# A change to a kernel

A Trainium2 kernel in raw Bass. Each change is traced through the code before it is run; then its result is given, and at the end why.

## The inputs

From the reference program:

~~~python
kernel_name = 'mk_gnn_resnorm_d4_gnn_r16_6fe312'
~~~

The reference program's inputs, by name, type and shape:

~~~text
x: float32 [6250, 128]
src: int32 [106250]
dst: int32 [106250]
edge_attr_64: float32 [106250, 64]
L0_gnn_W1: float32 [128, 128]
L0_gnn_b1: float32 [128]
L0_gnn_W2: float32 [128, 128]
L0_gnn_b2: float32 [128]
L1_gnn_W1: float32 [128, 128]
L1_gnn_b1: float32 [128]
L1_gnn_W2: float32 [128, 128]
L1_gnn_b2: float32 [128]
L1_gnn_W3: float32 [128, 128]
L1_gnn_b3: float32 [128]
L1_gnn_W4: float32 [128, 128]
L1_gnn_b4: float32 [128]
L2_gnn_Wn: float32 [128, 128]
L2_gnn_bn: float32 [128]
L2_gnn_We: float32 [64, 128]
L2_gnn_be: float32 [128]
L2_gnn_resid: float32 [1, 128]
L3_gnn_W_l0: float32 [128, 128]
L3_gnn_b_l0: float32 [128]
L3_gnn_W_r0: float32 [128, 128]
L3_gnn_W_l1: float32 [128, 128]
L3_gnn_b_l1: float32 [128]
L3_gnn_W_r1: float32 [128, 128]
~~~

## The kernel

This version passes the check below. Parts that the changes do not touch are left out, as marked.

~~~python
import concourse.bass as bass
from concourse import mybir
from contextlib import ExitStack
P = 128
def build(nc, a, out):
    fp32 = mybir.dt.float32
    i32 = mybir.dt.int32
    f16 = mybir.dt.float16
    ALU = mybir.AluOpType
    ACT = mybir.ActivationFunctionType
    AX = mybir.AxisListType.X
    ds = bass.ds
    N, D = a["x"].shape
    E, DE = a["edge_attr_64"].shape
    NB = -(-N // P)
    NP = NB * P
    NTAIL = N - (NB - 1) * P
    J = 17
    GE = P * J
    NG = -(-E // GE)
    PTAIL = (E - (NG - 1) * GE) // J
    assert PTAIL * J == E - (NG - 1) * GE
    NT = NG * J
    PADNODE = NP - 1
    QB = 7
    NQ = NB // QB
    QN = QB * P
    UN = QN // 2
    EPS = 1e-5
    FAR = 1.0e6
    NU = NP // UN
    UH = NU // 2
    SLOTS = 3 * P
    WIN = 256
    MARGIN = 64
    LAG = 2
    G0 = [next(g for g in range(NG + 1) if g == NG or (P * g - MARGIN) // UN >= s) for s in range(NU + 1)]
    G0[0] = 0
    DLO = [UN * u // P for u in range(NU)]
    CENTRE = 14
    RING = 4
    SR = 4
    Hd = nc.dram_tensor("h_rows", (NP, D), fp32).ap()
    Gd = nc.dram_tensor("sum_rows", (NP, D), fp32).ap()
    Ed = nc.dram_tensor("attr_rows", (NP, D), fp32).ap()
    dinv_d = nc.dram_tensor("dinv_vec", (NP,), fp32).ap()
    rc_d = nc.dram_tensor("rc_vec", (NP,), fp32).ap()
    cnt_d = nc.dram_tensor("cnt_vec", (NP,), fp32).ap()
    Td = nc.dram_tensor("edge_table", (NU * NB * SLOTS, 2), f16).ap()
    Ad = nc.dram_tensor("adjacency", (2, NB, P, UH * UN), f16).ap()
    PASSES = ["cnt", "attr"] + list(range(8))
    SELF = [0, 1, 2, 3, 4]
    with ExitStack() as ctx:
        def sb(name, shape, dt=fp32):
            return ctx.enter_context(nc.sbuf_tensor(name, shape, dt))
        def sem(name):
            return ctx.enter_context(nc.semaphore(name))
        XN = sb("XN", [P, NP])
        HN = sb("HN", [P, NP])
        HR = sb("HR", [P, NP])
        AGN = sb("AGN", [P, NP])
        AT = sb("AT", [P, NP])
        TB = sb("TB", [P, NP])
        RBW = sb("RBW", [P, NP + 2 * MARGIN])
        RB = RBW[:, MARGIN:MARGIN + NP]
        S5 = sb("S5", [P, UH * UN // 2])
        ST = sb("ST", [P, NB, 6])
        MV = sb("MV", [P, NB, 2])
        VE = sb("VE", [P, NB])
        SD = sb("SD", [P, NB])
        RS = sb("RS", [P, NB])
# ... lines 72 to 77 left out
        WR = AT[:, 0:6 * P].rearrange("p (k f) -> p k f", k=6)
        WT = sb("WT", [P, 6, P])
        WN = sb("WN", [P, 5, P])
        We2 = sb("We2", [P, P])
        BC = sb("BC", [P, 4])
        BR = sb("BR", [P, 7, P])
        CN = sb("CN", [P, NB])
# ... lines 85 to 89 left out
        SQ = sb("SQ", [P, NB])
# ... lines 91 to 96 left out
        HI = AGN[:, 0:NP // 2].bitcast(f16)
        LO = AGN[:, NP // 2:NP].bitcast(f16)
        MX = sb("MX", [P, NQ])
# ... lines 100 to 103 left out
        SC = sb("SC", [P, 9, 2])
        iot = sb("iot", [P, UN], f16)
        iok = sb("iok", [P, 2, NB], f16)
        Lt = sb("Lt", [P, P], f16)
        Uc = sb("Uc", [P, P], f16)
        I16 = sb("I16", [P, P], f16)
# ... lines 110 to 114 left out
        MXE = sb("MXE", [P, NG])
        NS = dstI[:, :].bitcast(fp32)
        sni = sb("sni", [P, 2, J], i32)
        nsv = sb("nsv", [P, 2, J])
        KEY, BASE, RK, CAP, PAYW, UU, SB = (HR[:, k * NT:(k + 1) * NT] for k in range(7))
        KEY16 = HR[:, 7 * NT:7 * NT + (NT + 1) // 2].bitcast(f16)[:, 0:NT]
        PAY = PAYW.bitcast(f16).rearrange("p (t c) -> p t c", c=2)
        off = [0]
        def carve(cols, shape=None, dt=f16):
            w = cols // (2 if dt == f16 else 1)
            v = TB[:, off[0]:off[0] + w]
            off[0] += w
            return v.bitcast(f16) if dt == f16 else (v.bitcast(dt) if dt != fp32 else v)
        OHK = [carve(4 * 2 * NB).rearrange("p (a c) -> p a c", a=4) for _ in range(2)]
        OHS = [carve(3 * P).rearrange("p (k c) -> p k c", k=3) for _ in range(3)]
        OHD = [[carve(UN) for _ in range(3)] for _ in range(3)]
        A16 = [[carve(UN) for _ in range(3)] for _ in range(2)]
        TAB = [carve(2 * SLOTS) for _ in range(2)]
        SLD = [carve(6 * NB, dt=fp32).rearrange("p (k n) -> p k n", n=NB) for _ in range(2)]
        S16 = [carve(3 * NB + 1)[:, 0:3 * NB].rearrange("p (k n) -> p k n", n=NB) for _ in range(2)]
        JK = [carve(2 * NB) for _ in range(4)]
        POS = [carve(4, dt=i32) for _ in range(SR)]
        PST = [carve(8).rearrange("p (a c) -> p a c", c=2) for _ in range(SR)]
        TI = HN[:, 0:NT].bitcast(i32)
        TF = HN[:, NT:2 * NT]
        TG = HN[:, 2 * NT:3 * NT]
        FILL = HN[:, 3 * NT:3 * NT + NU * NB * SLOTS // P].bitcast(f16)
        AE = [TB[:, k * J * DE:(k + 1) * J * DE] for k in range(2)]
        AHL = [HN[:, k * J * DE:(k + 1) * J * DE].bitcast(f16).rearrange("p (j f) -> p j f", j=J) for k in range(2)]
        OHW = [HN[:, (k + 1) * J * P:(k + 2) * J * P].bitcast(f16).rearrange("p (j f) -> p j f", j=J) for k in range(1)]
        OHW.append(TB[:, J * P:2 * J * P].bitcast(f16).rearrange("p (j f) -> p j f", j=J))
        PS = ctx.enter_context(nc.psum_tensor("PS", [P, 4096], fp32))
        RP = PS[:, 0:1024]
        BP = [PS[:, 512 * (2 + k):512 * (2 + k) + UN] for k in range(3)]
        AGG, CNT = PS[:, 2560:2560 + UN], PS[:, 3072:3072 + UN]
        TP = PS[:, 3584:4096].bitcast(f16)
        CH = PS[:, 3584:4096]
        WTP = PS[:, 2560:2560 + 6 * P]
        AGB = [PS[:, 512 * k:512 * k + UN] for k in range(UH)]
        X, Y, Z = PS[:, 0:1024], PS[:, 1024:2048], PS[:, 2048:3072]
        PB, PC = PS[:, 3072:3072 + P], PS[:, 3584:3584 + P]
# ... lines 156 to 194 left out
        s_oh, s_rp, s_rk = sem("key_hot"), sem("rank_counts"), sem("rank_read")
        s_pos, s_pay = sem("positions_staged"), sem("payload_staged")
        s_sct = [sem(f"edges_scattered_{r}") for r in range(SR)]
        s_tabl = [sem("table_loaded_0"), sem("table_loaded_1")]
        s_tt, s_sld = sem("table_turned"), sem("bucket_edges_ready")
        s_ohb, s_bm, s_ev8, s_spm = sem("edge_hot"), sem("block_counted"), sem("block_copied"), sem("block_used")
# ... lines 201 to 219 left out
        XU = {0: 0, 1: 7, 4: 14}
        YU = {p: 7 * p for p in range(8)}
        ZU = {4: 0, 5: 7, 6: 14}
        TU = {0: 0, 1: 7, 2: 14, 3: 21, 4: 28, 5: 35, 6: 42}
        LU = {0: 0, 4: 1, 5: 8, 7: 15}
        MEASURED = [0, 2, 3, 4, 5, 7]
        SMALL = [1, 6]
        EDGES = 8
        CU = {p: (k, (s_c1, s_c2, s_c3, s_c4)) for k, p in enumerate([0, 2, 3, 4, 5, 7])}
        CU[EDGES] = (0, (s_d1, s_d2, s_d3, s_d4))
        RES = {4: 1, 5: 2, 7: 3}
        EM = {1: (0, 17), 2: (17, 33), 3: (33, 49)}
        def agu(p):
            return 7 * p + (7 if p >= 4 else 0)
        def atu(p):
            return NU * p
        NGS = [G0[s + 1] - G0[s] for s in range(NU)]
        def scattered(s, r, it=None):
            n = 16 * sum(len(range(r, J, SR)) * NGS[x] for x in range(min(s, NU)))
            return n if it is None else n + (it - r) * (16 // SR) * NGS[s]
        def ahead(u):
            out_ = []
            for b in range(DLO[u], min(DLO[u] + 4, NB)):
                lo, hi = max(P * b, UN * u), min(P * b + P, UN * u + UN)
                if lo < hi:
                    out_.append((b, lo - P * b, lo - UN * u, hi - lo))
            return out_
        def bank(p, k):
            return (Y, Z if p < 2 else Y if p == 4 else X)[k]
        def in_turn(eng, body):
            with eng.Fori(0, NQ // 2) as i:
                for k in range(2):
                    body(2 * i + k, k)
            body(NQ - 1, 0)
        def ring(p):
            r = (TB if p == 5 else HR)[:, :].bitcast(f16)
            return [r[:, k * UH * UN:(k + 1) * UH * UN] for k in range(RING)] + [S5[:, :].bitcast(f16)]
        def iterations(eng, body):
            for r in range(SR):
                body(r, r)
            with eng.Fori(1, J // SR) as i:
                for r in range(SR):
                    body(SR * i + r, r)
            body(J - 1, 0)
        def builds(it):
            return 1 if isinstance(it, int) and it == 16 else 3
        def slots_of(it, a_):
            return 3 if isinstance(it, int) and 3 * it + a_ < 4 else 2
        def half_of(it):
            return it // 2 if isinstance(it, int) else None
        end = slice((NG - 1) * J, NT)
        block = ctx.enter_context(nc.Block())
        def tiles(eng, body):
            with eng.Fori(0, NG - 1) as g:
                with eng.Fori(0, J) as j:
                    body(g, j, g * J + j, P)
            with eng.Fori(0, J) as j:
                body(NG - 1, j, (NG - 1) * J + j, PTAIL)
        def rows(t):
            return t.rearrange("(b p) f -> p b f", p=P)
        def blk(t):
            return t[:, :].rearrange("p (b f) -> p b f", f=P)
        flags = {}
        def read_flag(eng, name):
            eng.wait_ge(s_flag, 1)
            flags[name] = eng.value_load(flag[0:1, 0:1], min_val=0, max_val=1)
        @block.sync
        def _(sp):
# ... lines 288 to 308 left out
            for s in range(NU + LAG):
                if 1 <= s <= NU:
# ... lines 311 to 313 left out
                    if u >= 2:
                        sp.wait_ge(s_tt, u - 1)
                    t = Td.rearrange("(u n r) c -> u n (r c)", u=NU, n=NB)[u]
                    for n0, sb0, n in ((0, DLO[u], NB - DLO[u]), (NB - DLO[u], 0, DLO[u])):
                        if n:
                            sp.dma_start(TAB[u % 2][n0:n0 + n, :], t[sb0:sb0 + n, :]).then_inc(s_tabl[u % 2], 16)
                u = s - LAG
                if u < 0:
                    continue
                def store(it, r):
                    b = r % 2
                    for a_ in range(builds(it)):
                        n = 3 * it + a_
                        sp.wait_ge(s_ev8, NB * u + n + 1)
                        k = (n + DLO[u]) % NB
                        sp.dma_start(Ad[u // UH][ds(k, 1) if not isinstance(k, int) else slice(k, k + 1), :,
                                                 (u % UH) * UN:(u % UH + 1) * UN].rearrange("o p c -> p (o c)"),
                                     A16[b][a_]).then_inc(s_aw[b][a_], 16)
                iterations(sp, store)
            for b in range(2):
                for a_ in range(3):
                    sp.wait_ge(s_aw[b][a_], 16 * NU * (9 if (b, a_) == (0, 0) else 8))
            read_flag(sp, "sp")
            def tables(p, h, g0):
                sp.dma_start(rows(Hd), h).then_inc(s_tab[p], 16)
                sp.dma_start(rows(Gd), g0).then_inc(s_tab[p], 16)
            flat = [P, NB, P]
            zero = zeros[:, :].unsqueeze(1).to_broadcast(flat)
            def attr_tile(g, j, t, n):
                sp.wait_ge(s_held, t + 1)
                size = GE if n == P else E - (NG - 1) * GE
                sp.dma_start(at[0:n, 0:DE], a["edge_attr_64"][ds(g * GE, size) if n == P else slice(g * GE, E), :]
                             .rearrange("(p j) f -> p j f", j=J)[:, ds(j, 1), :]).then_inc(s_attr, 16)
            def general(p):
                h = blk(XN if p in (0, 6) else HN)
                tables(p, h, h if p in SELF else zero)
                sp.wait_ge(s_sc[p], 16 * NT)
                sp.wait_ge(s_split, 7 * p + 7)
                if p == 4:
                    sp.dma_start(blk(AGN), rows(Ed)).then_inc(s_agn, 16)
                    sp.wait_ge(s_ax, agu(4))
                sp.dma_start(blk(AGN), rows(Gd)).then_inc(s_agn, 16)
                sp.wait_ge(s_agn, 16 * (p + 1 + (p >= 4)))
# ... lines 357 to 363 left out
            with sp.Else():
                sp.wait_ge(s_at, NU)
                sp.dma_start(cnt_d.rearrange("(o n) -> o n", o=1), RB[0:1, :]).then_inc(s_cv, 16)
                sp.sem_inc(s_cn, 16)
# ... lines 368 to 383 left out
            def blocks(p):
                slot = ring(p)
                for h in range(2):
                    n = 2 * (p - 1) + h
                    sp.wait_ge(s_af[RING], n + 1)
                    sp.dma_start(slot[RING], Ad[h][0]).then_inc(s_al[RING], 16)
                    with sp.Fori(0, (NB - 1) // RING) as i:
                        for m in range(RING):
                            sp.wait_ge(s_af[m], 12 * n + i + 1)
                            sp.dma_start(slot[m], Ad[h][ds(RING * i + 1 + m, 1), :, :].rearrange("o p c -> p (o c)")).then_inc(s_al[m], 16)
# ... lines 394 to 410 left out
        def _(pool):
# ... lines 412 to 439 left out
                def scatter(it, r):
                    n = 17 * s + it + 1
                    pool.wait_ge(s_pay, n)
                    pool.sem_inc(s_scrap, 1)
                    pool.wait_ge(s_pos, n)
                    pool.sem_inc(s_scrap, 1)
                    for a_ in range(NGS[s]):
                        g_.indirect_dma_start(out=Td[:, :], out_offset=bass.IndirectOffsetOnAxis(ap=POS[r][:, a_:a_ + 1], axis=0),
                                              in_=PST[r][:, a_, :], in_offset=None, bounds_check=NU * NB * SLOTS - 1,
                                              oob_is_err=False).then_inc(s_sct[r], 16)
# ... lines 450 to 481 left out
                def tile(g, j, t, n):
                    pool.wait_ge(s_stage, NT * PASSES.index(p) + t + 1)
                    pool.sem_inc(s_scrap, 1)
                    g_.indirect_dma_start(out=msg, out_offset=None, in_=Hd[:, :],
                                          in_offset=bass.IndirectOffsetOnAxis(ap=si[:, 0:1], axis=0)).then_inc(s_g[p], 16)
                    g_.indirect_dma_start(out=old, out_offset=None, in_=Gd[:, :],
                                          in_offset=bass.IndirectOffsetOnAxis(ap=di[:, 0:1], axis=0)).then_inc(s_old[p], 16)
                    pool.wait_ge(s_new, NT * PASSES.index(p) + t + 1)
                    pool.sem_inc(s_scrap, 1)
                    g_.indirect_dma_start(out=Gd[:, :], out_offset=bass.IndirectOffsetOnAxis(ap=xi[:, 0:1], axis=0),
                                          in_=new, in_offset=None, bounds_check=NP - 1,
                                          oob_is_err=False).then_inc(s_sc[p], 16)
# ... lines 494 to 496 left out
                def gather(g, k):
                    g_.tensor_copy(sni[:, k, :], srcI[:, ds(g * J, J)])
                    pool.drain()
                    for j in range(J):
                        g_.indirect_dma_start(out=nsv[:, k, j:j + 1], out_offset=None, in_=table,
                                              in_offset=bass.IndirectOffsetOnAxis(ap=sni[:, k, j:j + 1], axis=0)).then_inc(s_nsg[k], 16)
                def keep(g, k, uses):
                    pool.wait_ge(s_nsg[k], 16 * J * uses)
                    pool.sem_inc(s_scrap, 1)
                    g_.tensor_copy(NS[:, ds(g * J, J)], nsv[:, k, :]).then_inc(s_nsc, 1)
# ... lines 507 to 513 left out
            def residual_bias(k, n):
                pool.wait_ge(s_h, 7 * n)
                with pool.Fori(0, NQ) as q:
                    x = XN[:, ds(q * QN, QN)].rearrange("p (b f) -> p b f", f=P)
                    g_.tensor_tensor(x, x, BR[:, k, :].unsqueeze(1).to_broadcast([P, QB, P]), ALU.add)
                pool.drain().then_inc(s_res, 1)
            def residual_2():
                pool.wait_ge(s_h, 7 * 5)
                pool.wait_ge(s_zf, ZU[4] + 7)
                with pool.Fori(0, NQ) as q:
                    h = HR[:, ds(q * QN, QN)].rearrange("p (b f) -> p b f", f=P)
                    x = XN[:, ds(q * QN, QN)].rearrange("p (b f) -> p b f", f=P)
                    g_.tensor_tensor(h, h, BR[:, 6, :].unsqueeze(1).to_broadcast([P, QB, P]), ALU.add)
                    pool.drain()
                    g_.tensor_tensor(h, h, idg[:, ds(q * QB, QB)].unsqueeze(2).to_broadcast([P, QB, P]), ALU.mult)
                    pool.drain()
                    g_.tensor_tensor(x, x, h, ALU.add)
                pool.drain().then_inc(s_res, 1)
            def neighbour_rows():
                with pool.Fori(0, NQ) as q:
                    cols = ds(q * QN, QN)
                    pool.wait_ge(s_xfree, q + XU[4] + 2)
                    pool.sem_inc(s_scrap, 1)
                    g_.tensor_tensor(HN[:, cols].rearrange("p (b f) -> p b f", f=P), HR[:, cols].rearrange("p (b f) -> p b f", f=P),
                                     BR[:, 3, :].unsqueeze(1).to_broadcast([P, QB, P]), ALU.add).then_inc(s_row, 1)
            with pool.If(flags["pool"]):
                for p in PASSES:
# ... lines 541 to 548 left out
            with pool.Else():
# ... lines 550 to 552 left out
                def weighted(g, k, uses):
                    e3 = AE[k].rearrange("p (j f) -> p j f", j=J)
                    pool.wait_ge(s_ael[k], uses)
                    pool.sem_inc(s_scrap, 1)
                    g_.tensor_tensor(e3, e3, NS[:, ds(g * J, J)].unsqueeze(2).to_broadcast([P, J, DE]), ALU.mult).then_inc(s_aes, 1)
                at1 = [16 * ((NG + 1) // 2), 16 * (NG // 2)]
                weighted(0, 0, at1[0] + 16)
# ... lines 560 to 569 left out
        def _(dve):
            v = nc.vector
            def three(ap):
                return ap.rearrange("p (b f) -> p b f", f=P)
# ... lines 574 to 618 left out
            def low_half(p, q, source):
                cols = ds(q * QN, QN)
                dve.wait_ge(s_hi, q + 7 * p + 1)
                v.scalar_tensor_tensor(out=LO[:, cols], in0=source[:, cols], scalar=SC[:, p, 0:1], in1=HI[:, cols],
                                       op0=ALU.mult, op1=ALU.subtract).then_inc(s_split, 1)
            def split(p, source):
                dve.drain().then_inc(s_scale, 1)
                with dve.Fori(0, NQ) as q:
                    low_half(p, q, source)
            def prelude():
                dve.wait_ge(s_wt, 1)
                v.tensor_copy(WT[:, :, :].rearrange("p k f -> p (k f)"), WTP)
                dve.wait_ge(s_x, 32)
                for q in range(NQ):
                    v.tensor_reduce(MX[:, q:q + 1], XN[:, q * QN:(q + 1) * QN], axis=AX, op=ALU.max, apply_absolute_value=True)
                dve.drain()
                measure(0)
                split(0, XN)
            for s in range(NU + LAG):
# ... lines 638 to 640 left out
                def indicators(m, k_, part=None):
                    n = NB * u + m
                    ks = range(3 if isinstance(m, int) and m < 4 else 2)
                    if part is not None:
                        ks = ks[:1] if part == 0 else ks[1:]
                    if part == 1:
                        pass
                    elif isinstance(m, int) and m == 0:
                        if n:
                            dve.wait_ge(s_bm, n)
                    elif not (isinstance(n, int) and n <= 2):
                        dve.wait_ge(s_bm, n - 2)
                    if part != 1:
                        n_ = 3 if isinstance(m, int) and m < 4 else 2
                        v.tensor_tensor(OHS[k_][:, 0:n_, :], iot[:, 0:P].unsqueeze(1).to_broadcast([P, n_, P]),
                                        S16[u % 2][:, 0:n_, ds(m, 1)].to_broadcast([P, n_, P]), ALU.is_equal)
                    for k in ks:
                        last = v.tensor_scalar(OHD[k_][k], iot[:, :], SLD[u % 2][:, 2 * k + 1, ds(m, 1)], None, ALU.is_equal)
                    if part != 0:
                        last.then_inc(s_ohb, 1)
                def hot(it, b, ng):
                    v.tensor_tensor(OHK[b][:, 0:ng, :], iok[:, :, :].rearrange("p a c -> p (a c)").unsqueeze(1).to_broadcast([P, ng, 2 * NB]),
                                    KEY16.rearrange("p (g j) -> p g j", j=J)[:, G0[s]:G0[s] + ng, ds(it, 1)].to_broadcast([P, ng, 2 * NB]),
                                    ALU.is_equal).then_inc(s_oh, 1)
                def positions(it, r, ng):
                    dve.wait_ge(s_rk, G0[s] * J + (it + 1) * ng)
                    if s or not isinstance(it, int) or it >= SR:
                        dve.wait_ge(s_sct[r], scattered(s, r, it))
                        dve.sem_inc(s_scrap, 1)
                    cols = slice(G0[s], G0[s] + ng)
                    v.tensor_tensor(POS[r][:, 0:ng].unsqueeze(2),
                                    RK.rearrange("p (g j) -> p g j", j=J)[:, cols, ds(it, 1)],
                                    BASE.rearrange("p (g j) -> p g j", j=J)[:, cols, ds(it, 1)], ALU.add).then_inc(s_pos, 1)
                def step(it, r):
                    b = r % 2
                    ng = NGS[s] if s < NU else 0
                    nb = builds(it) if u >= 0 else 0
                    n0 = G0[min(s, NU)] * J + it * ng
                    for a_ in range(max(ng, nb)):
                        if nb == 3:
                            for m, part in ([[(1, None)], [(2, 0)], [(2, 1), (3, 0)], [(3, 1)]] if ng == 4 else
                                            [[(1, None)], [(2, None)], [(3, None)]])[a_]:
                                indicators(3 * it + m, m % 3, part)
                        if ng and a_ == ng - 1 and not (isinstance(it, int) and it == J - 1):
                            hot(it + 1, 1 - b, ng)
                        if a_ == 0 and ng and not (isinstance(it, int) and it == 0):
                            positions(it - 1, (r - 1) % SR, ng)
                        if a_ < ng:
                            dve.wait_ge(s_rp, n0 + a_ + 1)
                            t = ds((G0[s] + a_) * J + it, 1)
                            v.scalar_tensor_tensor(out=JK[a_].rearrange("p (a c) -> p a c", a=2), in0=iok[:, :, :], scalar=KEY[:, t],
                                                   in1=RP[:, 64 * s:64 * s + 128].rearrange("p (a c) -> p a c", a=2)[:, :, 0:NB],
                                                   op0=ALU.is_equal, op1=ALU.mult, accum_out=RK[:, t]).then_inc(s_rk, 1)
                    if ng and isinstance(it, int) and it == J - 1:
                        positions(it, r, ng)
                if u >= 0:
                    dve.wait_ge(s_sld, u + 1)
                    indicators(0, 0)
                if s < NU:
                    hot(0, 0, NGS[s])
                iterations(dve, step)
            dve.wait_ge(s_f1, 1)
            v.tensor_reduce(fl[:, 0:1], RK, axis=AX, op=ALU.max).then_inc(s_f1, 1)
            dve.wait_ge(s_f2, 1)
            v.tensor_scalar(flag[:, :], CH[:, 0:1], 0.5, None, ALU.is_gt).then_inc(s_flag, 1)
            read_flag(dve, "dve")
# ... lines 707 to 735 left out
            def general_sums(p, done, n):
                with dve.Fori(0, NQ) as q:
                    dve.wait_ge(s_ax, agu(p) + q + 1)
                    cols = ds(q * QN, QN)
                    if p in (1, 2, 3, 6, 7):
                        v.tensor_tensor(AT[:, cols], X[:, 0:QN], RB[:, cols], ALU.mult).then_inc(done, n)
                    else:
                        v.tensor_copy(AT[:, cols], X[:, 0:QN]).then_inc(done, n)
                    dve.drain().then_inc(s_axf, 1)
# ... lines 745 to 757 left out
            with dve.If(flags["dve"]):
                v.tensor_copy(blk(HN), dinv[:, :].unsqueeze(2).to_broadcast([P, NB, P])).then_inc(s_deg, 1)
                dve.sem_inc(s_held, 1)
                general("attr")
                general(0)
                general_sums(0, s_at0, 1)
            def row(k):
                return BR[:, k, :].unsqueeze(1).to_broadcast([P, QB, P])
            def of(t, q):
                return t[:, ds(q * QB, QB)].unsqueeze(2).to_broadcast([P, QB, P])
            def statistics(q, at_=None):
                dve.drain()
                for b in range(QB):
                    st = ST[:, b, :] if at_ == 0 else ST[:, ds(q * QB + b, 1), :].rearrange("p o c -> p (o c)")
                    v.bn_stats(st, HN[:, ds(q * QN + b * P, P)])
            def deviations(blocks, n):
                dve.drain()
                for b in range(blocks):
                    v.bn_aggr(MV[:, b, :], ST[:, b, :])
                dve.drain()
                v.tensor_scalar(VE[:, 0:blocks], MV[:, 0:blocks, 1], EPS, None, ALU.add).then_inc(s_var, 1)
                dve.wait_ge(s_sd, n)
                v.reciprocal(RS[:, 0:blocks], SD[:, 0:blocks])
                dve.drain()
            def normalise(q, at_=None):
                for b in range(QB):
                    cols = ds(q * QN + b * P, P)
                    m, r = (MV[:, b, 0:1], RS[:, b:b + 1]) if at_ == 0 else (MV[:, ds(q * QB + b, 1), 0], RS[:, ds(q * QB + b, 1)])
                    last = v.tensor_scalar(XN[:, cols], HN[:, cols], m, r, ALU.subtract, ALU.mult)
                return last
            def biggest(q):
                v.tensor_reduce(MX[:, ds(q, 1)], HN[:, ds(q * QN, QN)], axis=AX, op=ALU.max, apply_absolute_value=True)
# ... lines 790 to 824 left out
                    def finish(q):
                        cols = ds(q * QN, QN)
                        normalise(q)
                        dve.drain()
                        v.tensor_tensor(three(HN[:, cols]), three(XN[:, cols]), of(dinv, q), ALU.mult).then_inc(s_h, 1)
# ... lines 830 to 850 left out
            def fast_sums(p, h):
                dve.wait_ge(s_agg, 2 * (p - 1) + h + 1)
                for k in range(UH):
                    cols = slice((UH * h + k) * UN, (UH * h + k + 1) * UN)
                    if p in (1, 2, 3, 6, 7):
                        v.scalar_tensor_tensor(out=AT[:, cols], in0=AGB[k], scalar=SC[:, p, 1:2], in1=RB[:, cols],
                                               op0=ALU.mult, op1=ALU.mult).then_inc(s_at, 1)
                    else:
                        v.tensor_scalar(AT[:, cols], AGB[k], SC[:, p, 1:2], None, ALU.mult).then_inc(s_at, 1)
            def edge_measure(g0, g1):
                def group(g, k, uses):
                    dve.wait_ge(s_ael[k], 16 * uses)
                    v.tensor_reduce(MXE[:, ds(g, 1)], AE[k], axis=AX, op=ALU.max, apply_absolute_value=True).then_inc(s_aem, 1)
                pairs = (g1 - g0) // 2
                with dve.Fori(0, pairs) as i:
                    for m in range(2):
                        group(2 * i + g0 + m, (g0 + m) % 2, i + (g0 + m) // 2 + 1)
                for g in range(g0 + 2 * pairs, g1):
                    group(g, g % 2, g // 2 + 1)
            def edge_sums():
# ... lines 871 to 876 left out
                def add(g, k):
                    dve.wait_ge(s_eam, g + 2)
                    win = RBW[:, ds(P * g, WIN)]
                    v.scalar_tensor_tensor(out=win, in0=CH[:, 0:WIN], scalar=SC[:, EDGES, 1:2], in1=win,
                                           op0=ALU.mult, op1=ALU.add).then_inc(s_eae, 1)
                def group(g, k):
                    e3 = AE[k].rearrange("p (j f) -> p j f", j=J)
                    if not isinstance(g, int):
                        dve.wait_ge(s_eam, g)
                    for j in range(J):
                        v.tensor_scalar(OHW[k][:, j, :], iot[:, 0:WIN], dstF[:, ds(g * J + j, 1)], None, ALU.is_equal)
                    dve.wait_ge(s_ahi, g + 1)
                    v.scalar_tensor_tensor(out=AHL[k][:, :, DE:2 * DE], in0=e3, scalar=SC[:, EDGES, 0:1], in1=AHL[k][:, :, 0:DE],
                                           op0=ALU.mult, op1=ALU.subtract).then_inc(s_ahl, 1)
                def pairs(i0, i1):
                    with dve.Fori(i0, i1) as i:
                        for m in range(2):
                            g = 2 * i + 1 + m
                            k = (m + 1) % 2
                            group(g, k)
                            dve.drain()
                            add(g - 1, 1 - k)
                            dve.drain()
# ... lines 900 to 923 left out
        def _(act):
            c = nc.scalar
            def high(p, q, source):
                cols = ds(q * QN, QN)
                c.activation(HI[:, cols], source[:, cols], ACT.Copy, scale=SC[:, p, 0:1]).then_inc(s_hi, 1)
            def highs_of(p, source, count):
                act.wait_ge(s_scale, count)
                with act.Fori(0, NQ) as q:
                    high(p, q, source)
            act.wait_ge(s_key, 1)
            for s in range(NU + LAG):
                u = s - LAG
                if s == 1:
                    highs_of(0, XN, 1)
                def step(it, r):
                    b = r % 2
                    if s < NU:
                        if s or not isinstance(it, int) or it >= SR:
                            act.wait_ge(s_sct[r], scattered(s, r, it))
                            act.sem_inc(s_scrap, 1)
                        ng = NGS[s]
                        c.copy(PST[r][:, 0:ng, :],
                               PAY.rearrange("p (g j) c -> p g j c", j=J)[:, G0[s]:G0[s] + ng, ds(it, 1), :].rearrange("p g o c -> p g (o c)")
                               ).then_inc(s_pay, 1)
                    if u < 0:
                        return
                    for a_ in range(builds(it)):
                        n = NB * u + 3 * it + a_
                        if isinstance(it, int) and 3 * it + a_ == 0:
                            if n:
                                act.wait_ge(s_spm, n)
                        elif not isinstance(n, int) or n > 5:
                            act.wait_ge(s_spm, n - 5)
                            act.sem_inc(s_scrap, 1)
                        use = u * (9 if (b, a_) == (0, 0) else 8)
                        if isinstance(it, int):
                            if use + it // 2:
                                act.wait_ge(s_aw[b][a_], 16 * (use + it // 2))
                        else:
                            act.wait_ge(s_aw[b][a_], 8 * (it - b) + 16 * use)
                            act.sem_inc(s_scrap, 1)
                        act.wait_ge(s_bm, n + 1)
                        c.copy(A16[b][a_], BP[a_]).then_inc(s_ev8, 1)
                iterations(act, step)
                if 1 <= s <= NU:
                    w = s - 1
                    if w >= 2:
                        act.wait_ge(s_ohb, NB * (w - 1))
                    act.wait_ge(s_tt, w + 1)
                    c.copy(S16[w % 2], TP[:, 0:6 * 64].rearrange("p (k c n) -> p k c n", k=3, c=2)[:, :, 0, 0:NB])
                    c.copy(SLD[w % 2], TP[:, 0:6 * 64].rearrange("p (k n) -> p k n", n=64)[:, :, 0:NB]).then_inc(s_sld, 1)
                if u >= 0:
                    cols = slice(UN * u, UN * (u + 1))
                    act.wait_ge(s_un, u + 1)
                    c.copy(RB[:, cols], CNT)
                    c.activation(AT[:, cols], AGG, ACT.Copy, scale=SC[:, 0, 1:2]).then_inc(s_at, 1)
            read_flag(act, "act")
            act.wait_ge(s_sq, 1)
            c.activation(SQ[:, :], c1[:, :], ACT.Sqrt).then_inc(s_sr, 1)
            def root(n, blocks):
                act.wait_ge(s_var, n)
                c.activation(SD[:, 0:blocks], VE[:, 0:blocks], ACT.Sqrt).then_inc(s_sd, 1)
            def load(g, k, full=True):
                n = P if full else PTAIL
                act.dma_start(AE[k][0:n, :], a["edge_attr_64"][ds(g * GE, GE) if full else slice(g * GE, E), :]
                              .rearrange("(p j) f -> p (j f)", j=J)).then_inc(s_ael[k], 16)
            def reload(g, k, full=True):
                act.wait_ge(s_aem, g - 1)
                load(g, k, full)
            for p in range(8):
                if p == 4:
                    with act.If(flags["act"]):
                        with act.Fori(0, NQ) as q:
                            act.wait_ge(s_ax, agu(4) - 7 + q + 1)
                            c.copy(RB[:, ds(q * QN, QN)], X[:, 0:QN])
                            act.drain().then_inc(s_axf, 1)
                    with act.Else():
# ... lines 1001 to 1005 left out
                        def highs(g, k):
                            if not (isinstance(g, int) and g == 0):
                                act.wait_ge(s_eam, g)
                                act.sem_inc(s_scrap, 1)
                            act.wait_ge(s_aes, g + 1)
                            c.activation(AHL[k][:, :, 0:DE], AE[k].rearrange("p (j f) -> p j f", j=J), ACT.Copy,
                                         scale=SC[:, EDGES, 0:1]).then_inc(s_ahi, 1)
                        def refill(g, k, full=True):
                            act.wait_ge(s_ahl, g - 1)
                            load(g, k, full)
# ... lines 1016 to 1059 left out
                elif p in (4, 5, 6):
                    def turned(q):
                        act.wait_ge(s_zf, q + ZU[p] + 1)
                        c.copy(TB[:, ds(q * QN, QN)], Z[:, 0:QN])
                        act.drain().then_inc(s_tb, 1)
                        act.sem_inc(s_zfree, 1)
                        if p == 5:
                            high(6, q, XN)
                    def keep(q):
                        act.wait_ge(s_xf, q + XU[4] + 1)
                        c.copy(HR[:, ds(q * QN, QN)], X[:, 0:QN]).then_inc(s_xfree, 1)
                    if p == 4:
                        for q in range(2):
# ... lines 1073 to 1095 left out
                else:
                    with act.Fori(0, NQ) as q:
                        root(q + LU[p] + 1, QB)
                if p < 7 and p not in (0, 5):
                    highs_of(p + 1, HN, 1 + len([x for x in MEASURED if 0 < x <= p + 1]))
        @block.tensor
        def _(pe):
            t_ = nc.tensor
            def mm(out_, w, m, start=False):
                return t_.matmul(out_, w, m, start=start, stop=True, skip_group_check=True)
            pe.wait_ge(s_cst, 1)
            z16 = zeros[:, :].bitcast(f16)[:, 0:P]
            for k in range(2):
                mm(PS[:, 512 * k:512 * k + UN], z16, iot[:, :], start=True)
                mm(PS[:, 512 * k + UN:512 * k + 512], z16, iot[:, 0:512 - UN])
            for e in [s_xfree, s_yfree, s_zfree, s_axf, s_eam, s_eae] + s_af:
                pe.sem_inc(e, 1)
            def measured(p):
                n, (lane, line, one, spread) = CU[p]
                pe.wait_ge(lane, n + 1)
                t_.matmul(CH[0:1, 0:P], mx[:, 0:1], ident[:, :], start=True, stop=True).then_inc(line, 1)
                pe.wait_ge(one, n + 1)
                t_.matmul(CH[:, P:P + 1], ones[0:1, :], m1[0:1, 0:1], start=True, stop=True).then_inc(spread, 1)
            for s in range(NU + LAG):
                u = s - LAG
                if s == 1:
                    pe.wait_ge(s_w, 16 * 24)
                    for k in range(6):
                        last = t_.transpose(WTP[:, k * P:(k + 1) * P], WR[:, k, :], ident[:, :])
                    last.then_inc(s_wt, 1)
                    measured(0)
                if u == 0:
                    pe.wait_ge(s_split, NQ)
                def used(n, b, a_, first):
                    k = (n + DLO[u]) % NB
                    cols = ds(k * P, P) if not isinstance(k, int) else slice(k * P, k * P + P)
                    mm(AGG, HI[:, cols], A16[b][a_], start=first)
                    mm(AGG, LO[:, cols], A16[b][a_])
                    mm(CNT, O16[:, :], A16[b][a_], start=first).then_inc(s_spm, 1)
                def step(it, r):
                    b = r % 2
                    ng = NGS[s] if s < NU else 0
                    nb = builds(it) if u >= 0 else 0
                    both = range(2 if s + 1 < NU else 1)
                    t0 = G0[min(s, NU)] * J + it * ng
                    def count(w, a_):
                        for k in both:
                            last = mm(RP[:, 64 * (s + k):64 * (s + k) + NB], w[:, :], OHK[b][:, a_, NB * k:NB * k + NB])
                        return last
                    def rank(a_):
                        if a_ == 0:
                            pe.wait_ge(s_oh, J * s + it + 1)
                        count(Lt, a_).then_inc(s_rp, 1)
                    if ng:
                        rank(0)
                    for a_ in range(max(ng, nb)):
                        n = 3 * it + a_
                        N_ = NB * u + n
                        first = isinstance(n, int) and n == 0
                        if a_ < nb:
                            pe.wait_ge(s_ohb, N_ + 1)
                            if not (isinstance(N_, int) and N_ < 3):
                                pe.wait_ge(s_ev8, N_ if first else N_ - 2)
                            for k in range(slots_of(it, a_)):
                                last = mm(BP[a_], OHS[a_][:, k, :], OHD[a_][k], start=k == 0)
                            last.then_inc(s_bm, 1)
                        if a_ < ng:
                            pe.wait_ge(s_rk, t0 + a_ + 1)
                            count(Uc, a_)
                            if a_ + 1 < ng:
                                rank(a_ + 1)
                        if a_ < nb and not first:
                            if isinstance(n, int) and n == 1 and u:
                                pe.wait_ge(s_at, u)
                            pe.wait_ge(s_ev8, N_)
                            used(n - 1, b if a_ else 1 - b, (a_ - 1) % 3, isinstance(n, int) and n == 1)
                iterations(pe, step)
                if 1 <= s <= NU:
                    w = s - 1
                    pe.wait_ge(s_tabl[w % 2], 16 * sum(2 if DLO[x] else 1 for x in range(w % 2, w + 1, 2)))
                    if w:
                        pe.wait_ge(s_sld, w)
                    tab = TAB[w % 2].rearrange("p (r c) -> p r c", c=2)
                    for k in range(3):
                        for c in range(2):
                            q = 64 * (2 * k + c)
                            last = t_.transpose(TP[:, q:q + NB], tab[0:NB, P * k:P * (k + 1), c], I16[0:NB, 0:NB])
                    last.then_inc(s_tt, 1)
                if u >= 0:
                    pe.wait_ge(s_ev8, NB * (u + 1))
                    used(NB - 1, 0, 0, False)
                    for blk_, c0, d0, w_ in ahead(u):
                        for part in (HI, LO):
                            mm(AGG[:, d0:d0 + w_], part[:, blk_ * P:(blk_ + 1) * P], I16[:, c0:c0 + w_])
                    pe.drain().then_inc(s_un, 1)
            pe.wait_ge(s_f1, 2)
            t_.matmul(CH[:, 0:1], ones[:, :], fl[:, 0:1], start=True, stop=True).then_inc(s_f2, 1)
            read_flag(pe, "pe")
            def general(p):
                def tile(g, j, t, n):
                    m = NT * PASSES.index(p) + t + 1
                    pe.wait_ge(s_stage, m)
                    t_.matmul(PB, ones[:, :], Dg, start=True, stop=True).then_inc(s_bc, 1)
                    pe.wait_ge(s_m, m)
                    t_.matmul(PC, M, msg, start=True, stop=True).then_inc(s_cmb, 1)
                tiles(pe, tile)
            def sums(n, loaded):
                pe.wait_ge(s_agn, 16 * loaded)
                for q in range(NQ):
                    pe.wait_ge(s_axf, n + q + 1)
                    for b in range(QB):
                        last = t_.transpose(X[:, b * P:(b + 1) * P], AGN[:, ds(q * QN + b * P, P)], ident[:, :])
                    last.then_inc(s_ax, 1)
            def node_stage(p, n, q, parts):
                y = bank(p, q % 2)
                pe.wait_ge(s_yfree, n + q + (1 if q == 0 or p == 4 else 0))
                if q < 2 and p:
                    pe.wait_ge(s_at, atu(p) + UH + (4 if q == 0 else UH))
                for b in range(QB):
                    cols = slice(b * P, (b + 1) * P)
                    for k, (t, w) in enumerate(parts):
                        block_b = t[:, ds(q * QN + b * P, P)]
                        if w is None:
                            last = t_.transpose(y[:, cols], block_b, ident[:, :])
                        else:
                            last = t_.matmul(y[:, cols], block_b, w, start=k == 0, stop=k == len(parts) - 1)
                last.then_inc(s_yf, 1)
            def turn(p, q, source):
                pe.wait_ge(s_zfree, ZU[p] + q + 1)
                for b in range(QB):
                    last = t_.transpose(Z[:, b * P:(b + 1) * P], source[:, ds(q * QN + b * P, P)], ident[:, :])
                last.then_inc(s_zf, 1)
            def edge_group(g, k):
                pe.wait_ge(s_ahl, g + 1)
                if not (isinstance(g, int) and g == 0):
                    pe.wait_ge(s_eae, g + 1)
                for j in range(J):
                    last = mm(CH[:, 0:WIN], AHL[k][:, j, :], OHW[k][:, j, :], start=j == 0)
                last.then_inc(s_eam, 1)
            def fast(p):
                slot = ring(p)
                pe.wait_ge(s_tb, TU[p - 1] + 7)
                for h in range(2):
                    n = 2 * (p - 1) + h
                    def block_(k, m, use, first=False):
                        pe.wait_ge(s_al[m], 16 * use)
                        cols = ds(k * P, P) if not isinstance(k, int) else slice(k * P, k * P + P)
                        for part in (HI, LO):
                            for j in range(UH):
                                if first and part is HI and h:
                                    pe.wait_ge(s_at, atu(p) + j + 1)
                                last = mm(AGB[j], part[:, cols], slot[m][:, UN * j:UN * (j + 1)], start=first and part is HI)
                        last.then_inc(s_af[m], 1)
                    def four(i, edges=None):
                        for m in range(RING):
                            block_(RING * i + 1 + m, m, 12 * n + i + 1)
                            if edges and edges[m]:
                                edge_group(*edges[m])
                    if h == 0:
# ... lines 1255 to 1257 left out
                    def with_edges(i0, i1, g):
                        with pe.Fori(i0, i1) as i:
                            first_ = 6 * i + (g - 6 * i0)
                            four(2 * i, [None, (first_, 1), (first_ + 1, 0), (first_ + 2, 1)])
                            four(2 * i + 1, [None, (first_ + 3, 0), (first_ + 4, 1), (first_ + 5, 0)])
# ... lines 1263 to 1285 left out
            with pe.If(flags["pe"]):
                pe.wait_ge(s_at, NU)
                general("cnt")
                general("attr")
# ... lines 1290 to 1292 left out
            for p in range(8):
# ... lines 1294 to 1304 left out
                if p in (0, 1):
                    w = WT[:, 0, :] if p == 0 else WN[:, 0, :]
                    def hidden(q):
                        pe.wait_ge(s_xfree, XU[p] + q + 1)
                        if q < 4 and p:
                            pe.wait_ge(s_at, atu(p) + max(UH + 2, 2 * q + 2))
                        for h in range(2):
                            last = t_.matmul(X[:, 512 * h:512 * h + UN], w, AT[:, ds(q * QN + h * UN, UN)], start=True, stop=True)
                        last.then_inc(s_xf, 1)
                    hidden(0)
                    for q in range(NQ):
# ... lines 1316 to 1323 left out
                elif p == 4:
                    def layer_2(q):
                        pe.wait_ge(s_tb, TU[p] + q + 1)
                        pe.wait_ge(s_xfree, XU[p] + q + 1)
                        for b in range(QB):
                            last = t_.matmul(X[:, b * P:(b + 1) * P], TB[:, ds(q * QN + b * P, P)], WN[:, 4, :], start=True, stop=True)
                        last.then_inc(s_xf, 1)
                    for q in range(NQ + 3):
                        if q < NQ:
# ... lines 1333 to 1363 left out
_INS = ['x', 'src', 'dst', 'edge_attr_64', 'L0_gnn_W1', 'L0_gnn_b1', 'L0_gnn_W2', 'L0_gnn_b2', 'L1_gnn_W1', 'L1_gnn_b1',
# ... lines 1365 to 1367 left out
def kernel(**inputs):
# ... lines 1369 to 1374 left out
    for name in _INS:
        v = _np.ascontiguousarray(inputs[name])
        arrays[f"in_{name}_dram"] = v
        aps[name] = nc.dram_tensor(f"in_{name}_dram", v.shape, _mybir.dt.from_np(v.dtype), kind="ExternalInput").ap()
    out = nc.dram_tensor("out_0_dram", inputs["x"].shape, _mybir.dt.float32, kind="ExternalOutput").ap()
# ... lines 1380 to 1383 left out
~~~

## The check

Each version is built for the chip and then run in the instruction-level simulator with its race detector on. The run must end, and the outputs must be finite and agree with the reference within bounds. A version can fail by a data race, a semaphore race, a deadlock, NaN or inf, wrong values, a read of memory that it has not written, or a refusal by the build. The simulator fills memory that was never written with NaN and refuses most reads of bytes that still belong to an earlier tile. The race detector takes semaphore waits and drains, with what follows from them, as order. Queue order serves between TensorE's matmuls and transposes, except in the row-tile case below; on another engine it does not order a compute instruction's write after an earlier compute instruction's read, whatever the distance. It also counts as data races, when nothing orders them, two engines on one PSUM bank and 32-partition quadrant, reads included; two matmuls from different row tiles of one tiling mode into one bank and quadrant; and two Pool instructions in which different Q7 cores both read or both write the same 16 partitions, the cores being counted from each operand's start partition. A wait on an engine's compute instruction covers its earlier compute instructions. Most reads of SBUF or PSUM bytes last written under another tensor's name are refused, padding included.

## Change 1, to the kernel above

~~~diff
--- before.py
+++ after.py
@@ -658,8 +658,8 @@
                         last = v.tensor_scalar(OHD[k_][k], iot[:, :], SLD[u % 2][:, 2 * k + 1, ds(m, 1)], None, ALU.is_equal)
                     if part != 0:
                         last.then_inc(s_ohb, 1)
-                def hot(it, b, ng):
-                    v.tensor_tensor(OHK[b][:, 0:ng, :], iok[:, :, :].rearrange("p a c -> p (a c)").unsqueeze(1).to_broadcast([P, ng, 2 * NB]),
+                def hot(it, r, ng):
+                    v.tensor_tensor(OHK[(r + s) % 2][:, 0:ng, :], iok[:, :, :].rearrange("p a c -> p (a c)").unsqueeze(1).to_broadcast([P, ng, 2 * NB]),
                                     KEY16.rearrange("p (g j) -> p g j", j=J)[:, G0[s]:G0[s] + ng, ds(it, 1)].to_broadcast([P, ng, 2 * NB]),
                                     ALU.is_equal).then_inc(s_oh, 1)
                 def positions(it, r, ng):
@@ -682,8 +682,8 @@
                                             [[(1, None)], [(2, None)], [(3, None)]])[a_]:
                                 indicators(3 * it + m, m % 3, part)
                         if ng and a_ == ng - 1 and not (isinstance(it, int) and it == J - 1):
-                            hot(it + 1, 1 - b, ng)
-                        if a_ == 0 and ng and not (isinstance(it, int) and it == 0):
+                            hot(it + 1, r + 1, ng)
+                        if a_ == 0 and ng and not (isinstance(it, int) and it < 2):
                             positions(it - 1, (r - 1) % SR, ng)
                         if a_ < ng:
                             dve.wait_ge(s_rp, n0 + a_ + 1)
@@ -691,7 +691,7 @@
                             v.scalar_tensor_tensor(out=JK[a_].rearrange("p (a c) -> p a c", a=2), in0=iok[:, :, :], scalar=KEY[:, t],
                                                    in1=RP[:, 64 * s:64 * s + 128].rearrange("p (a c) -> p a c", a=2)[:, :, 0:NB],
                                                    op0=ALU.is_equal, op1=ALU.mult, accum_out=RK[:, t]).then_inc(s_rk, 1)
-                    if ng and isinstance(it, int) and it == J - 1:
+                    if ng and isinstance(it, int) and it in (0, J - 1):
                         positions(it, r, ng)
                 if u >= 0:
                     dve.wait_ge(s_sld, u + 1)
@@ -937,6 +937,13 @@
                     highs_of(0, XN, 1)
                 def step(it, r):
                     b = r % 2
+                    if 1 <= s <= NU and isinstance(it, int) and it == J - 1:
+                        w = s - 1
+                        if w >= 2:
+                            act.wait_ge(s_ohb, NB * (w - 1))
+                        act.wait_ge(s_tt, w + 1)
+                        c.copy(S16[w % 2], TP[:, 0:6 * 64].rearrange("p (k c n) -> p k c n", k=3, c=2)[:, :, 0, 0:NB])
+                        c.copy(SLD[w % 2], TP[:, 0:6 * 64].rearrange("p (k n) -> p k n", n=64)[:, :, 0:NB]).then_inc(s_sld, 1)
                     if s < NU:
                         if s or not isinstance(it, int) or it >= SR:
                             act.wait_ge(s_sct[r], scattered(s, r, it))
@@ -965,13 +972,6 @@
                         act.wait_ge(s_bm, n + 1)
                         c.copy(A16[b][a_], BP[a_]).then_inc(s_ev8, 1)
                 iterations(act, step)
-                if 1 <= s <= NU:
-                    w = s - 1
-                    if w >= 2:
-                        act.wait_ge(s_ohb, NB * (w - 1))
-                    act.wait_ge(s_tt, w + 1)
-                    c.copy(S16[w % 2], TP[:, 0:6 * 64].rearrange("p (k c n) -> p k c n", k=3, c=2)[:, :, 0, 0:NB])
-                    c.copy(SLD[w % 2], TP[:, 0:6 * 64].rearrange("p (k n) -> p k n", n=64)[:, :, 0:NB]).then_inc(s_sld, 1)
                 if u >= 0:
                     cols = slice(UN * u, UN * (u + 1))
                     act.wait_ge(s_un, u + 1)
@@ -1136,11 +1136,22 @@
                     b = r % 2
                     ng = NGS[s] if s < NU else 0
                     nb = builds(it) if u >= 0 else 0
+                    if 1 <= s <= NU and isinstance(it, int) and it == J - 1:
+                        w = s - 1
+                        pe.wait_ge(s_tabl[w % 2], 16 * sum(2 if DLO[x] else 1 for x in range(w % 2, w + 1, 2)))
+                        if w:
+                            pe.wait_ge(s_sld, w)
+                        tab = TAB[w % 2].rearrange("p (r c) -> p r c", c=2)
+                        for k in range(3):
+                            for c in range(2):
+                                q = 64 * (2 * k + c)
+                                last = t_.transpose(TP[:, q:q + NB], tab[0:NB, P * k:P * (k + 1), c], I16[0:NB, 0:NB])
+                        last.then_inc(s_tt, 1)
                     both = range(2 if s + 1 < NU else 1)
                     t0 = G0[min(s, NU)] * J + it * ng
                     def count(w, a_):
                         for k in both:
-                            last = mm(RP[:, 64 * (s + k):64 * (s + k) + NB], w[:, :], OHK[b][:, a_, NB * k:NB * k + NB])
+                            last = mm(RP[:, 64 * (s + k):64 * (s + k) + NB], w[:, :], OHK[(r + s) % 2][:, a_, NB * k:NB * k + NB])
                         return last
                     def rank(a_):
                         if a_ == 0:
@@ -1170,17 +1181,6 @@
                             pe.wait_ge(s_ev8, N_)
                             used(n - 1, b if a_ else 1 - b, (a_ - 1) % 3, isinstance(n, int) and n == 1)
                 iterations(pe, step)
-                if 1 <= s <= NU:
-                    w = s - 1
-                    pe.wait_ge(s_tabl[w % 2], 16 * sum(2 if DLO[x] else 1 for x in range(w % 2, w + 1, 2)))
-                    if w:
-                        pe.wait_ge(s_sld, w)
-                    tab = TAB[w % 2].rearrange("p (r c) -> p r c", c=2)
-                    for k in range(3):
-                        for c in range(2):
-                            q = 64 * (2 * k + c)
-                            last = t_.transpose(TP[:, q:q + NB], tab[0:NB, P * k:P * (k + 1), c], I16[0:NB, 0:NB])
-                    last.then_inc(s_tt, 1)
                 if u >= 0:
                     pe.wait_ge(s_ev8, NB * (u + 1))
                     used(NB - 1, 0, 0, False)
~~~

### Trace

1. Hunks in order.
- DVE `hot`: picks `OHK[(r + s) % 2]` instead of `OHK[b]`.
- DVE `step`: calls `hot(it + 1, r + 1, ng)`; the in-step `positions(it - 1, …)` now skips `it < 2`.
- DVE `step` tail: `positions(it, r, ng)` runs at `it` 0 and 16. Touches POS, s_pos, s_sct, s_rk.
- ACT: the S16/SLD copies (waits s_ohb, s_tt; increment s_sld) move to the head of step 16, for 1 <= s <= NU.
- PE: the six TP transposes (waits s_tabl, s_sld; increment s_tt; bank 7) move to the head of step 16; `count` reads `OHK[(r + s) % 2]`.

2. Constants. `SM`-like values come from printed lines: `EM` ends at 49 and `7 * p` counts give NQ = 7, so NB = 49, NP = 6272, UN = 448, NU = 14, NG = 49. G0[0] is set to 0, and the others are the first g with g == NG or 128g - 64 >= 448s: 0, 4, 8, 11, 15, 18, 22, 25, 29, 32, 36, 39, 43, 46, 49. NGS is 4 or 3 for each bucket, never 1. "SM-like" has no meaning in the code; only the numbers are used.

3. Do writer and reader agree on the OHK slot? `iterations` gives r = it % 4, with it = 16 at r = 0. `hot(0, 0, …)` writes slot s % 2; PE it 0 reads (0 + s) % 2. From it = 3 the call passes r + 1 = 4, slot s % 2; PE it = 4, r = 0 reads s % 2. In the Fori trip i = 2, it = 9, r = 1 passes 2, slot s % 2; PE it = 10, r = 2 reads s % 2. From it = 15, r = 3 the slot is s % 2; PE it = 16 reads s % 2. They agree, and `pe.wait_ge(s_oh, J * s + it + 1)` still counts 17 per bucket.

4. Is a slot overwritten while PE still reads it? Inside a bucket, hot(it + 1) overwrites the slot of it - 1. It is issued at a_ = ng - 1 >= 2, after `dve.wait_ge(s_rp, n0 + a_ + 1)` for a_ = 0 of `it`. That increment is on rank(0) of `it`, which PE issues after the last `count(Uc, a_)` of it - 1. The Trainium skill states that matmuls start and complete in program order, so the read is over.

5. The bucket boundary is the sharper case, since s_sld no longer follows PE's it = 16. At s + 1, hot(0) writes slot (s + 1) % 2. In bucket s that slot was last read by it = 15 (3 + s). DVE has already waited on s_rp for it = 16, later in PE order than every count of it = 15. Then hot(1) at s + 1 writes slot s % 2, last read by it = 16 of s; DVE has by then waited s_rp of it = 0 in s + 1, issued after it. Under the old parity hot(0) would have met the it = 16 reads; the new parity closes this.

6. Are positions complete and in order? Step 0 tail does 0; step 1 skips; steps 2 and 3 do 1 and 2; a Fori trip does it - 1; step 16 does 15 at its head and 16 at its tail. That is 17 increments of s_pos, in order. The tail call at 0 uses `dve.wait_ge(s_rk, G0[s] * J + ng)`, met by the ng accumulating instructions of step 0 just issued; the read of RK is thus ordered. BASE and RK strides are unchanged.

7. Can the earlier wait at step 0 hang? For s >= 1 it is `s_sct[0] >= scattered(s, 0, 0)`, every ring 0 scatter of buckets below s, it = 16 included (5 per bucket: at s = 1, 16 * 5 * 4 = 320). Pool needs pos and pay of bucket s - 1, it 16. Pos was issued at the DVE tail of s - 1. Pay is issued by ACT in step 16 of s - 1, now after its s_tt wait, so that chain must be followed.

8. ACT at s - 1, step 16 waits s_tt >= s - 1, from PE step 16 of s - 1. PE there waits s_tabl for table s - 2, loaded by SP at s - 1. That table takes edges from groups of s - 3 and s - 2, whose scatters depend on earlier steps only. SP's own wait before the load is in left-out lines 311 to 313; the printed `sp.wait_ge(s_tt, u - 1)` with u = s - 2 asks for s_tt >= s - 3, long past. The chain runs backwards in s and has no cycle.

9. Does SP reach that load? Before loading at s it finishes the stores of s - 1, needing s_ev8 up to NB * (s - 2). ACT gives the last of these in step 16 of s - 1, after its s_tt wait, which needs the SP load at s - 1. SP issues that load ahead of those stores. No cycle.

10. Inside one bucket: PE reaches step 16 needing DVE step 15 and ACT steps to 15. ACT step 15 needs s_bm up to block 47, which PE issues in its step 15. DVE step 15 needs older scatters. None needs ACT step 16. ACT's s_ohb wait, 49 * (w - 1) with w = s - 1, asks for indicators through u = s - 3, all from the preceding s. Closed.

11. Are S16/SLD overwritten too early? At s the copy fills slot (s - 1) % 2; DVE is reading u = s - 2, the other slot. The previous user of the written slot is u = s - 3, covered by that s_ohb wait.

12. Bank 7. Transposes at s wait `s_sld >= w`, hence after ACT's reads at s - 1; ACT reads after s_tt. Between, AGG is bank 5, CNT bank 6, BP banks 2 to 4, RP banks 0 and 1. At s = 1 there is no s_sld wait, and CH of `measured(0)` shares bank 7. DVE's readers of it (`measure` is left out) precede s = 1's hot instructions, and PE has waited on s_oh through it = 15. No collision or accumulation flag in another bank arises.

13. What else leaned on s_sld or s_tt following step 16? `indicators(0, 0)` overwrites OHS[0] and OHD[0]; it has `dve.wait_ge(s_bm, n)` with n = 49u, covering all of u - 1. TAB reuse needs only s_tt, which follows the transposes. PE's BP reuse has s_ev8 (`N_ if first`), AGG has `s_at`. PST has s_sct. Each is explicit.

14. Edges: s = 14 still runs step 16 with ng = 0, and transposes table 13; s = 15 does not. At s = 1, u < 0, the ACT copies stand ahead of the `return`. New locals `w`, `last`, `tab` do not hide `count`'s parameters or ACT's `c`.

15. Weighing: no fault found. The riskiest access is DVE's hot(0) into OHK across a bucket boundary, since its old cover through s_sld was removed; the alternating slot and the s_rp wait of it = 16 close it. The remaining doubt lies in SP's unseen wait before the table load. The forecast is a pass.

Verdict before the run: it passes the check (chance of passing: 90 in 100).

### Result

The version passed the check.

## Why change 1 passed

A near version failed with a data race:

~~~text
RaceCondition: Single-core race (core 0)
WRITE(TB) without proper synchronization with prior op READ(TB) which is PE instruction #1017, but this WRITE is only synchronized with PE instructions through #1016.
Prior Instruction I-27246 :  PE Matmult wait:S[rank_read]>=187 out=[dt.float32@PS_set+128:[[4096, 128], [1, 49]]] in=[dt.float16@TB_set+196:[[12544, 128], [1, 49]], dt.float16@Uc_set:[[128, 128], [1, 128]]] start_tensor_calc=False stop_tensor_calc=True tile_size=(128, 128) tile_position=(0, 0) 
[cut]
~~~

From that version to this one:

~~~diff
--- before.py
+++ after.py
@@ -659,6 +659,6 @@
                     if part != 0:
                         last.then_inc(s_ohb, 1)
-                def hot(it, b, ng):
-                    v.tensor_tensor(OHK[b][:, 0:ng, :], iok[:, :, :].rearrange("p a c -> p (a c)").unsqueeze(1).to_broadcast([P, ng, 2 * NB]),
+                def hot(it, r, ng):
+                    v.tensor_tensor(OHK[(r + s) % 2][:, 0:ng, :], iok[:, :, :].rearrange("p a c -> p (a c)").unsqueeze(1).to_broadcast([P, ng, 2 * NB]),
                                     KEY16.rearrange("p (g j) -> p g j", j=J)[:, G0[s]:G0[s] + ng, ds(it, 1)].to_broadcast([P, ng, 2 * NB]),
                                     ALU.is_equal).then_inc(s_oh, 1)
@@ -683,5 +683,5 @@
                                 indicators(3 * it + m, m % 3, part)
                         if ng and a_ == ng - 1 and not (isinstance(it, int) and it == J - 1):
-                            hot(it + 1, 1 - b, ng)
+                            hot(it + 1, r + 1, ng)
                         if a_ == 0 and ng and not (isinstance(it, int) and it < 2):
                             positions(it - 1, (r - 1) % SR, ng)
@@ -1152,5 +1152,5 @@
                     def count(w, a_):
                         for k in both:
-                            last = mm(RP[:, 64 * (s + k):64 * (s + k) + NB], w[:, :], OHK[b][:, a_, NB * k:NB * k + NB])
+                            last = mm(RP[:, 64 * (s + k):64 * (s + k) + NB], w[:, :], OHK[(r + s) % 2][:, a_, NB * k:NB * k + NB])
                         return last
                     def rank(a_):
~~~

The delicate place is the bucket boundary. The move put PE's transposes ahead of step 16's counts, so `dve.wait_ge(s_sld, u + 1)` before the next `hot(0, 0, …)` no longer follows those counts. In the kernel above it did, and so protected a fixed slot there from s = 2 on.

The near version kept `OHK[b]`. Its message names a read with `wait:S[rank_read]>=187`, output at PS+128 and TB+196. That fits s = 2, it = 16, a_ = 2, k = 0: 8·17 + 16·3 + 3 = 187, 64·2 = 128, 2·98 = 196. It is the first matmul of `count(Uc, 2)`. The write is likely `hot(0, 0, …)` of s = 3, into the same slot 0. DVE's last s_rp wait covers `rank(2)`, likely #1016, and the `Uc` count comes after it.

With `OHK[(r + s) % 2]` in writer and reader, s = 3 starts in slot 1, last read at s = 2, it = 15. DVE has already waited on s_rp for it = 16, issued after those reads. `hot(1)` returns to slot 0 only after s_rp of the new it = 0. The deciding rule is the check's: waits give order, and a wait on an engine's compute instruction covers its earlier compute instructions.

On a chip. No chip run of this version is shown, and a pass in the simulator leaves that open.

The trace in hindsight. The forecast was right. Step 5 decided it: it saw that s_sld had ceased to follow it = 16, and that the slot parity plus the s_rp wait replaced it. The near run bears out its words "hot(0) would have met the it = 16 reads".

The G0 list, 320, the 17 positions and the s_ev8 and s_ohb bounds recount.

Step 12 leaned on the unseen `measure` and an unseen place for the prelude when it said DVE's readers of CH "precede s=1's hot instructions". Steps 8 and 15 left SP's unseen wait open. The pass settles both doubts for the simulator: no race on bank 7 and no hang was reported.

To carry over. When a producer is moved ahead of a loop's last reads, check which buffer reuse had relied on its semaphore for cover. If alternating slots replace that cover, recount writer and reader parity across the boundary of an odd-length loop and name the wait that follows the slot's last read.
